# A change to a kernel

A Trainium2 kernel in raw Bass. Each change is traced through the code before it is run; then its result is given, and at the end why.

## The inputs

From the reference program:

~~~python
kernel_name = 'mk_decoder_preln_d1_seqx_r8_63d117'
~~~

The reference program's inputs, by name, type and shape:

~~~text
x: float32 [4, 512, 128]
ctx_1024: float32 [4, 77, 128]
L0_attn_wq: float32 [1024, 128]
L0_attn_wk: float32 [1024, 128]
L0_attn_wv: float32 [1024, 128]
L0_attn_wo: float32 [128, 1024]
L0_xattn_Wq: float32 [128, 128]
L0_xattn_bq: float32 [128]
L0_xattn_Wk: float32 [128, 128]
L0_xattn_bk: float32 [128]
L0_xattn_Wv: float32 [128, 128]
L0_xattn_bv: float32 [128]
L0_xattn_Wo: float32 [128, 128]
L0_xattn_bo: float32 [128]
L0_xattn_raw_thresholds: float32 [16, 1, 1]
L0_ffn_router_w: float32 [8, 128]
L0_ffn_experts_bias: float32 [8]
L0_ffn_w1: float32 [8, 128, 256]
L0_ffn_w3: float32 [8, 128, 256]
L0_ffn_w2: float32 [8, 256, 128]
L0_ffn_sw1: float32 [1, 128, 256]
L0_ffn_sw3: float32 [1, 128, 256]
L0_ffn_sw2: float32 [1, 256, 128]
~~~

## The kernel

This version passes the check below. Parts that the changes do not touch are left out, as marked.

~~~python
from contextlib import ExitStack
import concourse.bass as bass
from concourse import mybir
F32 = mybir.dt.float32
F32R = mybir.dt.float32r
U32 = mybir.dt.uint32
ALU = mybir.AluOpType
ACT = mybir.ActivationFunctionType
AX = mybir.AxisListType
P = 128
B, S, D = 4, 512, 128
NT = B * S // P
EPS = 1e-5
C, DH = 16, 64
GT = 32
POS = GT * C
HG = 8
PT = HG * GT
PARTS = B * S // PT
KB = POS // P
STEPS = HG * KB
LAG_ST, LAG_SM = 2, 8
XH, XD, XK = 16, 8, 77
XF = XH * XK
XC = (XF + P - 1) // P
XL = XF - (XC - 1) * P
E, HID = 8, 256
HC = (E + 1) * HID // P
def wait_for(eng, sem, count):
    if not (isinstance(count, int) and count <= 0):
        eng.wait_ge(sem, count)
class Chain:
    def __init__(self, eng, sem):
        self.eng, self.sem, self.count = eng, sem, 0
    def link(self, instruction):
        self.count += 1
        instruction.then_inc(self.sem, 1)
        return instruction
    def wait(self):
        self.eng.wait_ge(self.sem, self.count)
def normalize(dve, chain, x, stats, moments, rstd, work, xn, root_wanted, root_ready, xn_ready):
    for t in range(NT):
        chain.link(dve.bn_stats(stats[:, t, :], x[:, t, :]))
    chain.wait()
    for t in range(NT):
        chain.link(dve.bn_aggr(moments[:, t, :], stats[:, t, :]))
    chain.wait()
    var = work[:, 0, :]
    dve.tensor_scalar(var, moments[:, :, 1], EPS, None, ALU.add).then_inc(root_wanted, 1)
    dve.wait_ge(root_ready, 1)
    chain.link(dve.reciprocal(rstd[:, 0, :], work[:, 2, :]))
    chain.wait()
    chain.link(dve.tensor_tensor(work[:, 1, :], rstd[:, 0, :], rstd[:, 0, :], ALU.mult))
    chain.wait()
    chain.link(dve.tensor_tensor(work[:, 1, :], work[:, 1, :], var, ALU.mult))
    chain.wait()
    chain.link(dve.tensor_scalar(work[:, 1, :], work[:, 1, :], -0.5, 1.5, ALU.mult, ALU.add))
    chain.wait()
    chain.link(dve.tensor_tensor(rstd[:, 1, :], rstd[:, 0, :], work[:, 1, :], ALU.mult))
    chain.wait()
    for t in range(NT):
        last = dve.tensor_scalar(xn[:, t, :], x[:, t, :], moments[:, t, 0:1],
                                 rstd[:, 1, t:t + 1], ALU.subtract, ALU.mult)
    last.then_inc(xn_ready, 1)
def transpose_tokens(pe, xn, ident, banks, xn_ready, xnT_full, xnT_ready):
    pe.wait_ge(xn_ready, 1)
    for q in range(NT // 4):
        if q >= 2:
            pe.wait_ge(xnT_ready, q - 1)
        for i in range(4):
            last = pe.transpose(banks[:, q % 2, i * P:(i + 1) * P], xn[:, 4 * q + i, :], ident[:])
        last.then_inc(xnT_full, 1)
def round_tokens(act, banks, xnT_hi, xnT_full, xnT_hi_ready):
    for q in range(NT // 4):
        act.wait_ge(xnT_full, q + 1)
        act.activation(xnT_hi[:, q * 512:(q + 1) * 512], banks[:, q % 2, :], ACT.Copy).then_inc(xnT_hi_ready, 1)
def token_rests(dve, banks, xnT_hi, xnT_lo, xnT_hi_ready, xnT_ready):
    for q in range(NT // 4):
        cols = slice(q * 512, (q + 1) * 512)
        dve.wait_ge(xnT_hi_ready, q + 1)
        dve.tensor_tensor(xnT_lo[:, cols], banks[:, q % 2, :], xnT_hi[:, cols].bitcast(F32),
                          ALU.subtract).then_inc(xnT_ready, 1)
JOBS = {0: ("qk", 0), 1: ("qk", 1), 2: ("wo", 0), 3: ("wo", 1),
        **{s: ("qk", s - 2) for s in range(4, 18)},
        18: ("v", 0), 19: ("v", 1), 24: ("v", 2), 31: ("v", 3)}
def jobs_of(has_before, has_next):
    return {s: j for s, j in JOBS.items() if (has_before if j[0] == "wo" else has_next)}
FIRST_JOBS = [("qk", i) for i in range(C)] + [("v", i) for i in range(HG // 2)]
def jobs_before(part):
    return (part + 1) * len(FIRST_JOBS)
def self_attention(nc, sb, psum, sem, t):
    x = t["x"]
    xnT_hi, xnT_lo = sb("xnT_hi", [P, B * S], F32R), sb("xnT_lo", [P, B * S], F32R)
    w_hi = sb("wqk_hi", [P, 2, C, 2, DH], F32R)
    w_lo = sb("wqk_lo", [P, 2, C, 2, DH], F32R)
    wvT, woT = sb("wvT", [P, C * DH], F32), sb("woT", [P, C // 2, D], F32)
    qk = [sb(f"qk{s}", [P, 2, HG, C, GT], F32R) for s in range(2)]
    q_lo = [sb(f"q_lo{s}", [P, HG, C, GT], F32R) for s in range(2)]
    values = sb("values", [P, HG, KB, 2, DH], F32)
    probs = sb("probs", [P, 4, POS], F32)
    attn = sb("attn", [P, C // 2, PT], F32)
    diag = sb("diag", [P, 2, KB, P], F32R)
    neg_max = sb("neg_max", [P, 4, KB], F32)
    ln_sum, inv_sum = sb("ln_sum", [DH, POS], F32), sb("inv_sum", [DH, 2, POS], F32)
    x_part = sb("x_part", [P, PT], F32)
    ones_f, ones = sb("ones_f", [P, P], F32), sb("ones", [P, P], F32R)
    stats, moments = sb("stats", [P, NT, 6], F32), sb("moments", [P, NT, 2], F32)
    rstd, work = sb("rstd", [P, 2, NT], F32), sb("work", [P, 3, NT], F32)
    ident = t["ident"]
    w_raw = probs[:].rearrange("p a b -> p (a b)").rearrange("p (w c d) -> p w c d", w=2, c=C)
    xn = attn[:].rearrange("p a b -> p (a b)").rearrange("p (t d) -> p t d", t=NT)
    sc = psum("scores", [P, 2, POS], F32)
    st = psum("scoresT", [P, 2, POS], F32)
    ov = psum("out_and_sum", [P, 2, POS], F32)
    pj = psum("projected", [P, 2, POS], F32)
    x_loaded, w_loaded, wv_loaded = sem("x_loaded"), sem("w_loaded"), sem("wv_loaded")
    root_wanted, root_ready = sem("root_wanted"), sem("root_ready")
    dve_chain = sem("dve_chain")
    xn_ready, xnT_full, xnT_hi_ready, xnT_ready = sem("xn_ready"), sem("xnT_full"), sem("xnT_hi_ready"), sem("xnT_ready")
    w_hi_ready, w_ready, ones_ready = sem("w_hi_ready"), sem("w_ready"), sem("ones_ready")
    x_part_ready = sem("x_part_ready")
    job_full, hi_ready, qk_ready, v_ready = sem("job_full"), sem("hi_ready"), sem("qk_ready"), sem("v_ready")
    x_added = sem("x_added")
    sc_full, max_ready, diag_ready = sem("sc_full"), sem("max_ready"), sem("diag_ready")
    st_full, probs_ready = sem("st_full"), sem("probs_ready")
    ov_full, ln_ready, inv_ready, attn_ready = sem("ov_full"), sem("ln_ready"), sem("inv_ready"), sem("attn_ready")
    wo_full = sem("wo_full")
    def freed(job, part):
        kind, i = job
        if kind == "qk":
            return qk_ready, (part + 1) * C + i + 1
        if kind == "v":
            return v_ready, (part + 1) * (HG // 2) + i + 1
        return x_added, (part - 1) * 2 + i + 1
    def for_parts(eng, steps):
        steps(0, 0, False, True)
        with eng.Fori(0, (PARTS - 2) // 2) as r:
            steps(r * 2 + 1, 1, True, True)
            steps(r * 2 + 2, 0, True, True)
        steps(PARTS - 1, (PARTS - 1) % 2, True, False)
    with nc.Block() as block:
        @block.sync
        def _(sp):
            for q in range(4):
                sp.dma_start(x[:, 4 * q:4 * q + 4, :], t["x_in"][:, 4 * q:4 * q + 4, :]).then_inc(x_loaded, 16)
            sp.dma_start(ident[:], t["ident_in"]).then_inc(w_loaded, 16)
            sp.dma_start(w_raw[:, 0], t["wqT_in"]).then_inc(w_loaded, 16)
            sp.dma_start(w_raw[:, 1], t["wkT_in"]).then_inc(w_loaded, 16)
            sp.dma_start(wvT[:], t["wvT_in"]).then_inc(wv_loaded, 16)
            sp.dma_start(woT[:], t["woT_in"]).then_inc(wv_loaded, 16)
        @block.gpsimd
        def _(pool):
            pool.memset(ones_f[:], 1.0).then_inc(ones_ready, 1)
            pool.memset(values[:, :, :, 1, :], 1.0).then_inc(ones_ready, 1)
            pool.wait_ge(ones_ready, 2)
            pool.tensor_copy(ones[:], ones_f[:]).then_inc(ones_ready, 1)
            def part_of_x(part):
                at = bass.ds(part * PT, PT)
                pool.tensor_tensor(x_part[:], xnT_hi[:, at].bitcast(F32), xnT_lo[:, at].bitcast(F32),
                                   ALU.add).then_inc(x_part_ready, 1)
            def diagonal(g, gl):
                pool.wait_ge(max_ready, (g + 1) * KB)
                wait_for(pool, st_full, (g - 1) * KB)
                pool.tensor_tensor(diag[:, gl % 2], ident[:].rearrange("p (o d) -> p o d", o=1).broadcast_to([P, KB, P]),
                                   neg_max[:, gl % 4].rearrange("p (b o) -> p b o", o=1).broadcast_to([P, KB, P]),
                                   ALU.mult).then_inc(diag_ready, 1)
            def steps(part, slot, has_before, has_next):
                if has_next:
                    pool.wait_ge(v_ready, (part + 1) * (HG // 2))
                    part_of_x(part + 1)
                for gl in range(2, HG + 2 if has_next else HG):
                    diagonal(part * HG + gl, gl)
            pool.wait_ge(xnT_ready, 4)
            part_of_x(0)
            pool.wait_ge(w_loaded, 48)
            for g in range(2):
                diagonal(g, g)
            for_parts(pool, steps)
        @block.scalar
        def _(act):
            act.wait_ge(root_wanted, 1)
            act.activation(work[:, 2, :], work[:, 0, :], ACT.Sqrt).then_inc(root_ready, 1)
            act.wait_ge(w_loaded, 48)
            for w in range(2):
                act.activation(w_hi[:, w], w_raw[:, w].rearrange("p c (o d) -> p c o d", o=1).broadcast_to([P, C, 2, DH]),
                               ACT.Copy).then_inc(w_hi_ready, 1)
            round_tokens(act, pj, xnT_hi, xnT_full, xnT_hi_ready)
            def evacuate(job, slot, bank, part):
                kind, i = job
                if kind == "qk":
                    act.activation(qk[slot][:, :, :, i, :], pj[:, bank, :].rearrange("p (w g t) -> p w g t", w=2, g=HG),
                                   ACT.Copy).then_inc(hi_ready, 1)
                elif kind == "v":
                    act.activation(values[:, 2 * i:2 * i + 2, :, 0, :],
                                   pj[:, bank, :].rearrange("p (g b d) -> p g b d", g=2, b=KB),
                                   ACT.Copy).then_inc(v_ready, 1)
            def exponentials(m, ml):
                act.wait_ge(st_full, m + 1)
                act.activation(probs[:, ml % 4, :], st[:, ml % 2, :], ACT.Exp, scale=DH ** -0.5).then_inc(probs_ready, 1)
            def invert_sum(g, gl):
                act.wait_ge(ov_full, g + 1)
                act.activation(ln_sum[:], ov[DH:P, gl % 2, :], ACT.Ln).then_inc(ln_ready, 1)
                act.wait_ge(ln_ready, g + 1)
                act.activation(inv_sum[:, gl % 2, :], ln_sum[:], ACT.Exp, scale=-1.0).then_inc(inv_ready, 1)
            def steps(part, slot, has_before, has_next):
                jobs = jobs_of(has_before, has_next)
                order = list(jobs)
                for k in range(STEPS):
                    if k in jobs and jobs[k][0] != "wo":
                        act.wait_ge(job_full, jobs_before(part) + FIRST_JOBS.index(jobs[k]) + 1)
                        evacuate(jobs[k], 1 - slot, order.index(k) % 2, part)
                    if has_next or k + LAG_ST < STEPS:
                        exponentials(part * STEPS + k + LAG_ST, k + LAG_ST)
                    if k % KB == KB - 1:
                        invert_sum(part * HG + k // KB, k // KB)
            for n, job in enumerate(FIRST_JOBS):
                act.wait_ge(job_full, n + 1)
                evacuate(job, 0, n % 2, -1)
            for m in range(LAG_ST):
                exponentials(m, m)
            for_parts(act, steps)
        @block.vector
        def _(dve):
            chain = Chain(dve, dve_chain)
            dve.wait_ge(x_loaded, 64)
            normalize(dve, chain, x, stats, moments, rstd, work, xn, root_wanted, root_ready, xn_ready)
            for w in range(2):
                dve.wait_ge(w_hi_ready, w + 1)
                dve.tensor_tensor(w_lo[:, w], w_raw[:, w].rearrange("p c (o d) -> p c o d", o=1).broadcast_to([P, C, 2, DH]),
                                  w_hi[:, w].bitcast(F32), ALU.subtract).then_inc(w_ready, 1)
            token_rests(dve, pj, xnT_hi, xnT_lo, xnT_hi_ready, xnT_ready)
            def maximum(m, ml):
                dve.wait_ge(sc_full, m + 1)
                dve.tensor_reduce(neg_max[:, ml // KB % 4, ml % KB:ml % KB + 1], sc[:, ml % 2, :], AX.X, ALU.max,
                                  negate=True).then_inc(max_ready, 1)
            def rest(job, slot, bank, part):
                kind, i = job
                half = pj[:, bank, :].rearrange("p (w g t) -> p w g t", w=2, g=HG)
                if kind == "qk":
                    dve.wait_ge(hi_ready, (part + 1) * C + i + 1)
                    dve.tensor_tensor(q_lo[slot][:, :, i, :], half[:, 0], qk[slot][:, 0, :, i, :].bitcast(F32),
                                      ALU.subtract)
                    k_lo = qk[slot][DH:P, 1, :, i, :]
                    dve.tensor_tensor(k_lo, half[DH:P, 1], k_lo.bitcast(F32), ALU.subtract).then_inc(qk_ready, 1)
                elif kind == "wo":
                    dve.wait_ge(wo_full, (part - 1) * 2 + i + 1)
                    tile = bass.ds((part - 1) * 2 + i, 1)
                    dve.tensor_tensor(x[:, tile, :], x[:, tile, :], pj[:, bank, 0:D].rearrange("p (o d) -> p o d", o=1),
                                      ALU.add).then_inc(x_added, 1)
            def divide(g, gl):
                dve.wait_ge(inv_ready, g + 1)
                for odd in range(2):
                    view = lambda a: a.rearrange("p (c t) -> p c t", c=C)[:, odd::2, :]
                    out = dve.tensor_tensor(attn[DH * odd:DH * odd + DH, :, gl * GT:(gl + 1) * GT],
                                            view(ov[0:DH, gl % 2, :]), view(inv_sum[:, gl % 2, :]), ALU.mult)
                out.then_inc(attn_ready, 1)
            def steps(part, slot, has_before, has_next):
                jobs = jobs_of(has_before, has_next)
                order = list(jobs)
                for k in range(STEPS):
                    if has_next or k + LAG_SM < STEPS:
                        maximum(part * STEPS + k + LAG_SM, k + LAG_SM)
                    if k in jobs:
                        rest(jobs[k], 1 - slot, order.index(k) % 2, part)
                    if k % KB == KB - 1:
                        if k == KB - 1:
                            wait_for(dve, wo_full, part * 2)
                        divide(part * HG + k // KB, k // KB)
            for n, job in enumerate(FIRST_JOBS):
                rest(job, 0, n % 2, -1)
            for m in range(LAG_SM):
                maximum(m, m)
            for_parts(dve, steps)
            for i in range(2):
                rest(("wo", i), 0, i, PARTS)
        @block.tensor
        def _(pe):
            pe.wait_ge(w_loaded, 48)
            transpose_tokens(pe, xn, ident, pj, xn_ready, xnT_full, xnT_ready)
            def project(job, target, bank, free, part):
                kind, i = job
                if free is not None:
                    wait_for(pe, *free)
                if kind == "qk":
                    at = bass.ds(target * PT, PT)
                    for w in range(2):
                        out = pj[:, bank, w * PT:(w + 1) * PT]
                        hi = w_hi[:, w, i].rearrange("p o d -> p (o d)")
                        lo = w_lo[:, w, i].rearrange("p o d -> p (o d)")
                        pe.matmul(out, hi, xnT_hi[:, at], start=True, stop=False)
                        pe.matmul(out, hi, xnT_lo[:, at], start=False, stop=False)
                        last = pe.matmul(out, lo, xnT_hi[:, at], start=False, stop=True)
                elif kind == "v":
                    if i == 0:
                        pe.wait_ge(x_part_ready, target + 1)
                    wv = wvT[:].rearrange("p (b j d) -> p b j d", b=KB, j=4)
                    for e in range(2):
                        gl = 2 * i + e
                        for j in range(4):
                            last = pe.matmul(pj[GT * j:GT * j + GT, bank, e * 256:(e + 1) * 256],
                                             x_part[:, gl * GT:(gl + 1) * GT], wv[:, :, j, :], start=True, stop=True)
                else:
                    pe.wait_ge(attn_ready, (target + 1) * HG)
                    for c in range(C // 2):
                        last = pe.matmul(pj[:, bank, 0:D], attn[:, c, i * P:(i + 1) * P], woT[:, c, :],
                                         start=(c == 0), stop=(c == C // 2 - 1))
                    last.then_inc(wo_full, 1)
                    return
                last.then_inc(job_full, 1)
            def scores(m, ml, slot):
                b, g = ml % KB, ml // KB % HG
                wait_for(pe, max_ready, m - 1)
                flat = lambda w: qk[slot][:, w, g].rearrange("p c t -> p (c t)")
                pe.matmul(sc[:, ml % 2, :], flat(0)[:, b * P:(b + 1) * P], flat(1), start=True, stop=True)\
                  .then_inc(sc_full, 1)
            def weighted(m, ml, g):
                b, gl = ml % KB, ml // KB
                pe.wait_ge(probs_ready, m + 1)
                if b == 0:
                    wait_for(pe, attn_ready, g - 1)
                last = pe.matmul(ov[:, gl % 2, :], values[:, gl, b].rearrange("p o d -> p (o d)"),
                                 probs[:, ml % 4, :], start=(b == 0), stop=(b == KB - 1))
                if b == KB - 1:
                    last.then_inc(ov_full, 1)
            def scores_t_of(part, k, slot):
                b = k % KB
# ... lines 327 to 333 left out
                if b == 0:
                    pe.wait_ge(diag_ready, part * HG + k // KB + 1)
                pe.matmul(out, ones[:], diag[:, k // KB % 2].rearrange("p b q -> p (b q)"), start=False, stop=True)\
                  .then_inc(st_full, 1)
            def steps(part, slot, has_before, has_next):
                jobs = jobs_of(has_before, has_next)
                order = list(jobs)
                for k in range(STEPS):
                    if k == 0:
                        pe.wait_ge(v_ready, (part + 1) * (HG // 2))
                    weighted(part * STEPS + k, k, part * HG + k // KB)
                    if has_next or k + LAG_ST < STEPS:
                        scores_t_of(part, k + LAG_ST, slot)
                    if has_next or k + LAG_SM < STEPS:
                        ahead = k + LAG_SM
                        if ahead == STEPS:
                            pe.wait_ge(qk_ready, (part + 2) * C)
                        scores(part * STEPS + ahead, ahead, slot if ahead < STEPS else 1 - slot)
                    if k in jobs:
                        n = order.index(k)
                        free = (freed(jobs[order[n - 2]], part) if n >= 2 else
                                freed(("v", HG // 2 - 2 + n), part - 1))
                        target = part - 1 if jobs[k][0] == "wo" else part + 1
                        project(jobs[k], target, n % 2, free, part)
            pe.wait_ge(w_ready, 2)
            pe.wait_ge(xnT_ready, 4)
            pe.wait_ge(wv_loaded, 32)
            for n, job in enumerate(FIRST_JOBS):
                project(job, 0, n % 2, freed(FIRST_JOBS[n - 2], -1) if n >= 2 else None, -1)
            pe.wait_ge(qk_ready, C)
            pe.wait_ge(ones_ready, 3)
            for m in range(LAG_SM):
                scores(m, m, 0)
# ... lines 367 to 371 left out
PREP = [("v", 0, (0,)), ("v", 1, (1,)), ("v", 2, (2,)), ("q", 0, (0,)), ("wo", 0, (1,)),
        ("max", 0, (0, 1, 2)), ("max", 1, (0, 1, 2)), ("max", 2, (0, 1, 2)), ("max", 3, (0, 1, 2)), ("turn", 0, (0,))]
V_CHUNKS = [range(0, 4), range(4, 8), range(8, XC)]
MAX_HEADS = [range(0, 6), range(6, 12), range(12, 16)]
# ... lines 376 to 378 left out
        for kind, i, banks in PREP:
# ... lines 380 to 386 left out
PLAN = prepare_plan()
def rows_of(j):
    return P if j < XC - 1 else XL
def cross_attention(nc, sb, psum, sem, t):
    x, ident = t["x"], t["ident"]
    xn = sb("xn2", [P, NT, D], F32)
    xnT_hi, xnT_lo = sb("xnT2_hi", [P, B * S], F32R), sb("xnT2_lo", [P, B * S], F32R)
    stats, moments = sb("stats2", [P, NT, 6], F32), sb("moments2", [P, NT, 2], F32)
    rstd, work = sb("rstd2", [P, 2, NT], F32), sb("work2", [P, 3, NT], F32)
# ... lines 396 to 419 left out
    ov, z = psum("out2", [P, S], F32), psum("sum2", [P, S], F32)
    w_in, c_in, h_in, rep_in = sem("xw_loaded"), sem("ctx_loaded"), sem("heads_loaded"), sem("rep_loaded")
    root_wanted, root_ready, dve_chain = sem("root_wanted2"), sem("root_ready2"), sem("dve_chain2")
    xn_ready, xnT_full, xnT_hi_ready, xnT_ready = sem("xn_ready2"), sem("xnT_full2"), sem("xnT_hi_ready2"), sem("xnT_ready2")
    w_hi_ready, w_ready, head_row_ready = sem("xw_hi_ready"), sem("xw_ready"), sem("head_row_ready")
# ... lines 425 to 435 left out
    with nc.Block() as block:
        @block.sync
        def _(sp):
            for dst, src in ((wqT, "xwqT_in"), (wkT, "xwkT_in"), (wvT, "xwvT_in"), (woT, "xwoT_in"), (bias, "xbias_in")):
                sp.dma_start(dst[:], t[src]).then_inc(w_in, 16)
            sp.dma_start(ctxT[:], t["ctxT_in"]).then_inc(c_in, 16)
            sp.dma_start(thr[:, 0:1], t["thr_in"]).then_inc(c_in, 16)
            sp.dma_start(head_row[:], t["head_row_in"]).then_inc(h_in, 16)
            sp.dma_start(head_col[:], t["head_col_in"]).then_inc(h_in, 16)
            sp.dma_start(bo[:], t["bo_in"].partition_broadcast(P)).then_inc(h_in, 16)
            sp.dma_start(own_head[:], t["own_head_in"]).then_inc(h_in, 16)
            for b in range(B):
                src = t["ctxT_in"][:, b, :].rearrange("p (o k) -> p o k", o=1).broadcast_to([P, XH, XK])
                sp.dma_start(ctx_rep[:, b, :].rearrange("p (h k) -> p h k", h=XH), src).then_inc(rep_in, 16)
        @block.gpsimd
        def _(pool):
            def keys(b, part):
                w, half = part // 2, slice(8 * (part % 2), 8 * (part % 2) + 8)
                src, dst = ((k_hi, keys_hi), (k_lo, keys_lo))[w]
                pool.tensor_tensor(dst[:, b % 2, half, :],
                                   src[:, b, :].bitcast(F32).rearrange("p (o k) -> p o k", o=1).broadcast_to([P, 8, XK]),
                                   head_col[:, half].rearrange("p (h o) -> p h o", o=1).broadcast_to([P, 8, XK]),
                                   ALU.mult).then_inc(keys_ready, 1)
            pool.wait_ge(h_in, 64)
            pool.wait_ge(k_split, 1)
            for part in range(4):
                keys(0, part)
            pool.wait_ge(xn_ready, 1)
            pool.tensor_tensor(x[:], x[:], bo[:].rearrange("p (o d) -> p o d", o=1).broadcast_to([P, NT, D]),
                               ALU.add).then_inc(bo_added, 1)
            for b in range(B):
                for j in range(XC):
                    n, r = b * XC + j, rows_of(j)
                    if 1 <= j < 5 and b + 1 < B:
                        keys(b + 1, j - 1)
                    pool.wait_ge(e_ready, n + 1)
                    wait_for(pool, chunk_done, n - 2)
                    pool.tensor_tensor(p[0:r, n % 3], e[0:r, n % 3], mask[0:r, n % 3], ALU.mult).then_inc(p_ready, 1)
        @block.scalar
        def _(act):
            act.wait_ge(thr_done, 2)
            act.activation(thr[:, 3:4], thr[:, 2:3], ACT.Exp).then_inc(thr_step, 1)
            act.wait_ge(thr_step, 1)
            act.activation(thr[:, 4:5], thr[:, 3:4], ACT.Ln, bias=1.0).then_inc(thr_step, 1)
            act.wait_ge(root_wanted, 1)
            act.activation(work[:, 2, :], work[:, 0, :], ACT.Sqrt).then_inc(root_ready, 1)
            act.wait_ge(w_in, 80)
            act.activation(wq_hi[:], wqT[:], ACT.Copy).then_inc(w_hi_ready, 1)
            act.wait_ge(h_in, 64)
            act.activation(head_row_r[:], head_row[:], ACT.Copy).then_inc(head_row_ready, 1)
            act.wait_ge(k_ready, 1)
            act.activation(k_hi[:], k_all[:], ACT.Copy).then_inc(k_hi_ready, 1)
            act.wait_ge(setup_read, 1)
            round_tokens(act, pb, xnT_hi, xnT_full, xnT_hi_ready)
            def q_high(n, b):
                act.wait_ge(prep_full, n + 1)
                act.activation(q_hi[:, b % 2, :], pb[:, 0, :], ACT.Identity, bias=bias[:, 0:1]).then_inc(q_hi_ready, 1)
            for round_ in range(-1, B):
                if round_ >= 0:
                    for j in range(XC):
                        n, r = round_ * XC + j, rows_of(j)
                        if j == 4 and round_ + 1 < B:
                            q_high(index["q", 0, round_ + 1], round_ + 1)
                        act.wait_ge(shifted, n + 1)
                        wait_for(act, p_ready, n - 2)
                        act.activation(e[0:r, n % 3], sc[0:r, n % 3], ACT.Exp, scale=XD ** -0.5).then_inc(e_ready, 1)
                    act.wait_ge(num_ready, round_ + 1)
                    act.activation(out_T[:], num[:], ACT.Identity, bias=bias[:, 2:3]).then_inc(outT_ready, 1)
                else:
                    q_high(index["q", 0, 0], 0)
        @block.vector
        def _(dve):
            chain = Chain(dve, dve_chain)
            dve.wait_ge(c_in, 32)
            chain.link(dve.tensor_scalar(thr[:, 1:2], thr[:, 0:1], -1.0, None, ALU.mult))
            dve.tensor_reduce(ctx_sum[:], ctxT[:], AX.X, ALU.add).then_inc(sum_ready, 1)
            chain.wait()
            dve.tensor_tensor(thr[:, 2:3], thr[:, 0:1], thr[:, 1:2], ALU.min).then_inc(thr_done, 1)
# ... lines 514 to 518 left out
            chain.wait()
            dve.tensor_scalar(thr[:, 0:1], thr[:, 1:2], XD ** 0.5, None, ALU.mult).then_inc(thr_done, 1)
            dve.wait_ge(first_full, 1)
            dve.wait_ge(w_in, 80)
            dve.tensor_scalar(k_all[:].rearrange("p b k -> p (b k)"), pb[:, 0, 0:B * XK], bias[:, 1:2], None,
                              ALU.add).then_inc(k_ready, 1)
            dve.tensor_copy(v_sum[:], pb[:, 1, 0:B])
            dve.wait_ge(w_hi_ready, 1)
            dve.tensor_tensor(wq_lo[:], wqT[:], wq_hi[:].bitcast(F32), ALU.subtract).then_inc(w_ready, 1)
            dve.wait_ge(k_ready, 1)
            dve.wait_ge(k_hi_ready, 1)
            dve.tensor_tensor(k_lo[:], k_all[:], k_hi[:].bitcast(F32), ALU.subtract).then_inc(k_split, 1)
            dve.wait_ge(thr_full, 1)
            dve.tensor_copy(thr_col[:, 0:XC - 1], pb[:, 2, 0:XC - 1])
# ... lines 533 to 563 left out
            def finish(b):
# ... lines 565 to 570 left out
                dve.scalar_tensor_tensor(out=num[:], in0=none[:], scalar=v_sum[:, b:b + 1], in1=ov[:],
                                         op0=ALU.mult, op1=ALU.add).then_inc(group_read, 1)
                chain.wait()
                chain.link(dve.reciprocal(inv[:], total[:]))
                chain.wait()
                dve.wait_ge(group_read, b + 1)
                dve.tensor_tensor(num[:], num[:], inv[:], ALU.mult).then_inc(num_ready, 1)
            for n, kind, i, b, banks, _ in prep_of(-1):
                read(n, kind, i, b, banks)
# ... lines 580 to 596 left out
        def _(pe):
# ... lines 598 to 601 left out
            pe.matmul(pb[:, 0, 0:B * XK], wkT[:], ctxT[:].rearrange("p b k -> p (b k)"), start=True, stop=True)
            pe.matmul(pb[:, 1, 0:B], wvT[:], ctx_sum[:], start=True, stop=True).then_inc(first_full, 1)
            pe.wait_ge(thr_done, 3)
            for j in range(XC):
# ... lines 606 to 660 left out
            def weighted(b, j):
                n, r = b * XC + j, rows_of(j)
                pe.wait_ge(p_ready, n + 1)
                if j == 0:
                    wait_for(pe, group_read, b)
                pe.matmul(ov[:], vals[0:r, b % 2, j, :], p[0:r, n % 3, :], start=(j == 0), stop=(j == XC - 1))
                last = pe.matmul(z[:], own_head[0:r, j, :], p[0:r, n % 3, :], start=(j == 0), stop=(j == XC - 1))
                last.then_inc(chunk_done, 1)
# ... lines 669 to 685 left out
def mixture(nc, sb, psum, sem, t):
    x, ident = t["x"], t["ident"]
    xn = sb("xn3", [P, NT, D], F32)
    xnT_hi, xnT_lo = sb("xnT3_hi", [P, B * S], F32R), sb("xnT3_lo", [P, B * S], F32R)
    stats, moments = sb("stats3", [P, NT, 6], F32), sb("moments3", [P, NT, 2], F32)
    rstd, work = sb("rstd3", [P, 2, NT], F32), sb("work3", [P, 3, NT], F32)
# ... lines 692 to 704 left out
    root_wanted, root_ready, dve_chain = sem("root_wanted3"), sem("root_ready3"), sem("dve_chain3")
    xn_ready, xnT_full, xnT_hi_ready, xnT_ready = sem("xn_ready3"), sem("xnT_full3"), sem("xnT_hi_ready3"), sem("xnT_ready3")
# ... lines 707 to 710 left out
    NE = E + 1
    with nc.Block() as block:
        @block.sync
        def _(sp):
            sp.dma_start(router[:], t["router_in"]).then_inc(router_in, 16)
            sp.dma_start(route_bias[:], t["route_bias_in"].partition_broadcast(P)).then_inc(router_in, 16)
            sp.dma_start(expert_no[:], t["expert_no_in"].partition_broadcast(P)).then_inc(router_in, 16)
            for w in range(2):
                sp.dma_start(up[:, 0:E, w, :], t[f"up{w}_in"]).then_inc(up_in, 16)
                sp.dma_start(up[:, E, w, :], t[f"shared{w}_in"]).then_inc(up_in, 16)
            sp.dma_start(down[:, 0:2 * E, :], t["down_in"]).then_inc(w_in, 16)
            sp.dma_start(down[:, 2 * E:HC, :], t["shared_down_in"]).then_inc(w_in, 16)
            with sp.Fori(0, B) as b:
                sp.wait_ge(y_added, (b + 1) * NE)
                sp.dma_start(t["out"][:, bass.ds(b * 4, 4), :], x[:, bass.ds(b * 4, 4), :]).then_inc(stored, 16)
            sp.wait_ge(stored, 16 * B)
        @block.gpsimd
        def _(pool):
            pass
        @block.scalar
        def _(act):
            act.wait_ge(root_wanted, 1)
            act.activation(work[:, 2, :], work[:, 0, :], ACT.Sqrt).then_inc(root_ready, 1)
            act.wait_ge(router_in, 48)
            act.activation(router_hi[:], router[:], ACT.Copy).then_inc(router_hi_ready, 1)
            act.wait_ge(up_in, 64)
            for n in range(NE):
                act.activation(up_hi[:, n], up[:, n], ACT.Copy).then_inc(up_hi_ready, 1)
            round_tokens(act, g, xnT_hi, xnT_full, xnT_hi_ready)
            act.wait_ge(gap_ready, 1)
            act.activation(gap_e[:, 0, :], gap[:], ACT.Exp).then_inc(gap_e_ready, 1)
            with act.Fori(0, B) as b:
                for c in range(HC):
                    n = b * HC + c
                    act.wait_ge(gu_full, n + 1)
                    act.activation(gate[:, c % 3, :], g[:, c % 3, :], ACT.Silu).then_inc(gate_ready, 1)
# ... lines 747 to 856 left out
def build(nc, t):
    with ExitStack() as all_:
        t["x"] = all_.enter_context(nc.sbuf_tensor("x_res", [P, NT, D], F32))
        t["ident"] = all_.enter_context(nc.sbuf_tensor("ident", [P, P], F32))
        for layer in (self_attention, cross_attention, mixture):
            with ExitStack() as own:
                layer(nc, lambda n, s, d: own.enter_context(nc.sbuf_tensor(n, s, d)),
                      lambda n, s, d: own.enter_context(nc.psum_tensor(n, s, d)),
                      lambda n: all_.enter_context(nc.semaphore(n)), t)
def kernel(**inputs):
# ... lines 867 to 869 left out
    def get(name):
        return np.asarray(inputs[name])
# ... lines 872 to 902 left out
    for name, a in arrays.items():
        a = np.ascontiguousarray(a)
        feeds[f"in_{name}"] = a
        t[f"{name}_in"] = nc.dram_tensor(f"in_{name}", a.shape, F32, kind="ExternalInput").ap()
    by_tile = "b (t p) d -> p (b t) d"
    t["x_in"] = t["x_in"].rearrange(by_tile, p=P)
    t["out"] = nc.dram_tensor("out", (B, S, D), F32, kind="ExternalOutput").ap().rearrange(by_tile, p=P)
# ... lines 910 to 913 left out
~~~

## The check

Each version is built for the chip and then run in the instruction-level simulator with its race detector on. The run must end, and the outputs must be finite and agree with the reference within bounds. A version can fail by a data race, a semaphore race, a deadlock, NaN or inf, wrong values, a read of memory that it has not written, or a refusal by the build. The simulator fills memory that was never written with NaN and refuses most reads of bytes that still belong to an earlier tile.

## Change 1, to the kernel above

~~~diff
--- before.py
+++ after.py
@@ -20,6 +20,7 @@
 KB = POS // P
 STEPS = HG * KB
 LAG_ST, LAG_SM = 2, 8
+VL = DH + 2
 XH, XD, XK = 16, 8, 77
 XF = XH * XK
 XC = (XF + P - 1) // P
@@ -38,7 +39,7 @@
         return instruction
     def wait(self):
         self.eng.wait_ge(self.sem, self.count)
-def normalize(dve, chain, x, stats, moments, rstd, work, xn, root_wanted, root_ready, xn_ready):
+def statistics(dve, chain, x, stats, moments, rstd, work, root_wanted, root_ready):
     for t in range(NT):
         chain.link(dve.bn_stats(stats[:, t, :], x[:, t, :]))
     chain.wait()
@@ -58,6 +59,8 @@
     chain.wait()
     chain.link(dve.tensor_tensor(rstd[:, 1, :], rstd[:, 0, :], work[:, 1, :], ALU.mult))
     chain.wait()
+def normalize(dve, chain, x, stats, moments, rstd, work, xn, root_wanted, root_ready, xn_ready):
+    statistics(dve, chain, x, stats, moments, rstd, work, root_wanted, root_ready)
     for t in range(NT):
         last = dve.tensor_scalar(xn[:, t, :], x[:, t, :], moments[:, t, 0:1],
                                  rstd[:, 1, t:t + 1], ALU.subtract, ALU.mult)
@@ -80,35 +83,40 @@
         dve.wait_ge(xnT_hi_ready, q + 1)
         dve.tensor_tensor(xnT_lo[:, cols], banks[:, q % 2, :], xnT_hi[:, cols].bitcast(F32),
                           ALU.subtract).then_inc(xnT_ready, 1)
-JOBS = {0: ("qk", 0), 1: ("qk", 1), 2: ("wo", 0), 3: ("wo", 1),
-        **{s: ("qk", s - 2) for s in range(4, 18)},
-        18: ("v", 0), 19: ("v", 1), 24: ("v", 2), 31: ("v", 3)}
+JOBS = {0: ("xt", 0), 1: ("xt", 1), 2: ("wo", 0), 3: ("wo", 1),
+        **{s: ("qk", s - 4) for s in range(4, 20)},
+        20: ("v", 0), 21: ("v", 1), 24: ("v", 2), 31: ("v", 3)}
+FIRST_JOBS = [j for j in JOBS.values() if j[0] != "wo"]
 def jobs_of(has_before, has_next):
     return {s: j for s, j in JOBS.items() if (has_before if j[0] == "wo" else has_next)}
-FIRST_JOBS = [("qk", i) for i in range(C)] + [("v", i) for i in range(HG // 2)]
 def jobs_before(part):
     return (part + 1) * len(FIRST_JOBS)
 def self_attention(nc, sb, psum, sem, t):
     x = t["x"]
-    xnT_hi, xnT_lo = sb("xnT_hi", [P, B * S], F32R), sb("xnT_lo", [P, B * S], F32R)
+    xn = sb("xn_part", [P, PT // P, D], F32)
+    xT_hi, xT_lo = sb("xT_hi", [P, PT], F32R), sb("xT_lo", [P, PT], F32R)
+    x_part = sb("x_part", [P, PT], F32)
     w_hi = sb("wqk_hi", [P, 2, C, 2, DH], F32R)
     w_lo = sb("wqk_lo", [P, 2, C, 2, DH], F32R)
     wvT, woT = sb("wvT", [P, C * DH], F32), sb("woT", [P, C // 2, D], F32)
     qk = [sb(f"qk{s}", [P, 2, HG, C, GT], F32R) for s in range(2)]
     q_lo = [sb(f"q_lo{s}", [P, HG, C, GT], F32R) for s in range(2)]
-    values = sb("values", [P, HG, KB, 2, DH], F32)
-    probs = sb("probs", [P, 4, POS], F32)
+    v_hi = sb("v_hi", [P, HG, KB, 2, DH], F32R)
+    v_lo = sb("v_lo", [P, HG, KB, VL], F32R)
+    probs = sb("probs", [P, 2, POS], F32)
+    p_hi, p_lo = sb("p_hi", [P, 4, POS], F32R), sb("p_lo", [P, 4, POS], F32R)
     attn = sb("attn", [P, C // 2, PT], F32)
     diag = sb("diag", [P, 2, KB, P], F32R)
     neg_max = sb("neg_max", [P, 4, KB], F32)
-    ln_sum, inv_sum = sb("ln_sum", [DH, POS], F32), sb("inv_sum", [DH, 2, POS], F32)
-    x_part = sb("x_part", [P, PT], F32)
-    ones_f, ones = sb("ones_f", [P, P], F32), sb("ones", [P, P], F32R)
-    stats, moments = sb("stats", [P, NT, 6], F32), sb("moments", [P, NT, 2], F32)
-    rstd, work = sb("rstd", [P, 2, NT], F32), sb("work", [P, 3, NT], F32)
+    turned_spread = sb("turned_spread", [P, POS], F32)
+    turned, spread = turned_spread[0:DH, :], turned_spread[DH:P, :]
+    inv_sum = sb("inv_sum", [DH, POS // 32], F32)
+    ones = sb("ones", [P, P], F32R)
+    moments, rstd = sb("moments", [P, NT, 2], F32), sb("rstd", [P, 2, NT], F32)
+    stats = probs[:, 0, 0:NT * 6].rearrange("p (t n) -> p t n", n=6)
+    work = probs[:, 1, 0:NT * 3].rearrange("p (n t) -> p n t", t=NT)
     ident = t["ident"]
-    w_raw = probs[:].rearrange("p a b -> p (a b)").rearrange("p (w c d) -> p w c d", w=2, c=C)
-    xn = attn[:].rearrange("p a b -> p (a b)").rearrange("p (t d) -> p t d", t=NT)
+    w_raw = attn[:].rearrange("p a b -> p (a b)").rearrange("p (w c d) -> p w c d", w=2, c=C)
     sc = psum("scores", [P, 2, POS], F32)
     st = psum("scoresT", [P, 2, POS], F32)
     ov = psum("out_and_sum", [P, 2, POS], F32)
@@ -116,17 +124,19 @@
     x_loaded, w_loaded, wv_loaded = sem("x_loaded"), sem("w_loaded"), sem("wv_loaded")
     root_wanted, root_ready = sem("root_wanted"), sem("root_ready")
     dve_chain = sem("dve_chain")
-    xn_ready, xnT_full, xnT_hi_ready, xnT_ready = sem("xn_ready"), sem("xnT_full"), sem("xnT_hi_ready"), sem("xnT_ready")
+    xn_ready, xT_hi_ready, xT_ready = sem("xn_ready"), sem("xT_hi_ready"), sem("xT_ready")
     w_hi_ready, w_ready, ones_ready = sem("w_hi_ready"), sem("w_ready"), sem("ones_ready")
     x_part_ready = sem("x_part_ready")
-    job_full, hi_ready, qk_ready, v_ready = sem("job_full"), sem("hi_ready"), sem("qk_ready"), sem("v_ready")
+    job_full, hi_ready, qk_ready, v_hi_ready, v_ready = sem("job_full"), sem("hi_ready"), sem("qk_ready"), sem("v_hi_ready"), sem("v_ready")
     x_added = sem("x_added")
     sc_full, max_ready, diag_ready = sem("sc_full"), sem("max_ready"), sem("diag_ready")
-    st_full, probs_ready = sem("st_full"), sem("probs_ready")
-    ov_full, ln_ready, inv_ready, attn_ready = sem("ov_full"), sem("ln_ready"), sem("inv_ready"), sem("attn_ready")
+    st_full, p_hi_ready, p_lo_ready = sem("st_full"), sem("p_hi_ready"), sem("p_lo_ready")
+    ov_full, div_step, inv_ready, attn_ready = sem("ov_full"), sem("div_step"), sem("inv_ready"), sem("attn_ready")
     wo_full = sem("wo_full")
     def freed(job, part):
         kind, i = job
+        if kind == "xt":
+            return xT_ready, (part + 1) * (PT // P) + i + 1
         if kind == "qk":
             return qk_ready, (part + 1) * C + i + 1
         if kind == "v":
@@ -150,14 +160,17 @@
             sp.dma_start(woT[:], t["woT_in"]).then_inc(wv_loaded, 16)
         @block.gpsimd
         def _(pool):
-            pool.memset(ones_f[:], 1.0).then_inc(ones_ready, 1)
-            pool.memset(values[:, :, :, 1, :], 1.0).then_inc(ones_ready, 1)
-            pool.wait_ge(ones_ready, 2)
-            pool.tensor_copy(ones[:], ones_f[:]).then_inc(ones_ready, 1)
-            def part_of_x(part):
-                at = bass.ds(part * PT, PT)
-                pool.tensor_tensor(x_part[:], xnT_hi[:, at].bitcast(F32), xnT_lo[:, at].bitcast(F32),
-                                   ALU.add).then_inc(x_part_ready, 1)
+            pool.memset(ones[:].bitcast(F32), 1.0).then_inc(ones_ready, 1)
+            pool.memset(v_hi[:, :, :, 1, :].bitcast(F32), 1.0).then_inc(ones_ready, 1)
+            pool.memset(v_lo[:, :, :, DH:VL].bitcast(F32), 0.0).then_inc(ones_ready, 1)
+            def whole_tokens(target):
+                pool.wait_ge(xT_ready, (target + 1) * (PT // P))
+                pool.tensor_tensor(x_part[:], xT_hi[:].bitcast(F32), xT_lo[:].bitcast(F32), ALU.add)\
+                    .then_inc(x_part_ready, 1)
+            def low_probs(m, ml):
+                pool.wait_ge(p_hi_ready, m + 1)
+                pool.tensor_tensor(p_lo[:, ml % 4], probs[:, ml % 2], p_hi[:, ml % 4].bitcast(F32),
+                                   ALU.subtract).then_inc(p_lo_ready, 1)
             def diagonal(g, gl):
                 pool.wait_ge(max_ready, (g + 1) * KB)
                 wait_for(pool, st_full, (g - 1) * KB)
@@ -165,16 +178,20 @@
                                    neg_max[:, gl % 4].rearrange("p (b o) -> p b o", o=1).broadcast_to([P, KB, P]),
                                    ALU.mult).then_inc(diag_ready, 1)
             def steps(part, slot, has_before, has_next):
-                if has_next:
-                    pool.wait_ge(v_ready, (part + 1) * (HG // 2))
-                    part_of_x(part + 1)
-                for gl in range(2, HG + 2 if has_next else HG):
-                    diagonal(part * HG + gl, gl)
-            pool.wait_ge(xnT_ready, 4)
-            part_of_x(0)
+                for k in range(STEPS):
+                    if has_next or k + LAG_ST < STEPS:
+                        low_probs(part * STEPS + k + LAG_ST, k + LAG_ST)
+                    if k == 2 and has_next:
+                        whole_tokens(part + 1)
+                    if k % KB == KB - 1 and (has_next or k + LAG_SM < STEPS):
+                        gl = (k + LAG_SM) // KB
+                        diagonal(part * HG + gl, gl)
+            whole_tokens(0)
             pool.wait_ge(w_loaded, 48)
             for g in range(2):
                 diagonal(g, g)
+            for m in range(LAG_ST):
+                low_probs(m, m)
             for_parts(pool, steps)
         @block.scalar
         def _(act):
@@ -184,24 +201,22 @@
             for w in range(2):
                 act.activation(w_hi[:, w], w_raw[:, w].rearrange("p c (o d) -> p c o d", o=1).broadcast_to([P, C, 2, DH]),
                                ACT.Copy).then_inc(w_hi_ready, 1)
-            round_tokens(act, pj, xnT_hi, xnT_full, xnT_hi_ready)
             def evacuate(job, slot, bank, part):
                 kind, i = job
-                if kind == "qk":
+                if kind == "xt":
+                    act.activation(xT_hi[:, i * P:(i + 1) * P], pj[:, bank, 0:P], ACT.Copy).then_inc(xT_hi_ready, 1)
+                elif kind == "qk":
                     act.activation(qk[slot][:, :, :, i, :], pj[:, bank, :].rearrange("p (w g t) -> p w g t", w=2, g=HG),
                                    ACT.Copy).then_inc(hi_ready, 1)
                 elif kind == "v":
-                    act.activation(values[:, 2 * i:2 * i + 2, :, 0, :],
+                    act.activation(v_hi[:, 2 * i:2 * i + 2, :, 0, :],
                                    pj[:, bank, :].rearrange("p (g b d) -> p g b d", g=2, b=KB),
-                                   ACT.Copy).then_inc(v_ready, 1)
+                                   ACT.Copy).then_inc(v_hi_ready, 1)
             def exponentials(m, ml):
                 act.wait_ge(st_full, m + 1)
-                act.activation(probs[:, ml % 4, :], st[:, ml % 2, :], ACT.Exp, scale=DH ** -0.5).then_inc(probs_ready, 1)
-            def invert_sum(g, gl):
-                act.wait_ge(ov_full, g + 1)
-                act.activation(ln_sum[:], ov[DH:P, gl % 2, :], ACT.Ln).then_inc(ln_ready, 1)
-                act.wait_ge(ln_ready, g + 1)
-                act.activation(inv_sum[:, gl % 2, :], ln_sum[:], ACT.Exp, scale=-1.0).then_inc(inv_ready, 1)
+                wait_for(act, p_lo_ready, m - 1)
+                act.activation(probs[:, ml % 2, :], st[:, ml % 2, :], ACT.Exp, scale=DH ** -0.5)
+                act.activation(p_hi[:, ml % 4, :], st[:, ml % 2, :], ACT.Exp, scale=DH ** -0.5).then_inc(p_hi_ready, 1)
             def steps(part, slot, has_before, has_next):
                 jobs = jobs_of(has_before, has_next)
                 order = list(jobs)
@@ -211,8 +226,6 @@
                         evacuate(jobs[k], 1 - slot, order.index(k) % 2, part)
                     if has_next or k + LAG_ST < STEPS:
                         exponentials(part * STEPS + k + LAG_ST, k + LAG_ST)
-                    if k % KB == KB - 1:
-                        invert_sum(part * HG + k // KB, k // KB)
             for n, job in enumerate(FIRST_JOBS):
                 act.wait_ge(job_full, n + 1)
                 evacuate(job, 0, n % 2, -1)
@@ -223,12 +236,19 @@
         def _(dve):
             chain = Chain(dve, dve_chain)
             dve.wait_ge(x_loaded, 64)
-            normalize(dve, chain, x, stats, moments, rstd, work, xn, root_wanted, root_ready, xn_ready)
+            statistics(dve, chain, x, stats, moments, rstd, work, root_wanted, root_ready)
+            def tokens(target):
+                for i in range(PT // P):
+                    tile = bass.ds(target * (PT // P) + i, 1)
+                    last = dve.tensor_scalar(xn[:, i, :], x[:, tile, :].rearrange("p o d -> p (o d)"),
+                                             moments[:, tile, 0:1].rearrange("p o e -> p (o e)"),
+                                             rstd[:, 1, tile], ALU.subtract, ALU.mult)
+                last.then_inc(xn_ready, 1)
+            tokens(0)
             for w in range(2):
                 dve.wait_ge(w_hi_ready, w + 1)
                 dve.tensor_tensor(w_lo[:, w], w_raw[:, w].rearrange("p c (o d) -> p c o d", o=1).broadcast_to([P, C, 2, DH]),
                                   w_hi[:, w].bitcast(F32), ALU.subtract).then_inc(w_ready, 1)
-            token_rests(dve, pj, xnT_hi, xnT_lo, xnT_hi_ready, xnT_ready)
             def maximum(m, ml):
                 dve.wait_ge(sc_full, m + 1)
                 dve.tensor_reduce(neg_max[:, ml // KB % 4, ml % KB:ml % KB + 1], sc[:, ml % 2, :], AX.X, ALU.max,
@@ -236,7 +256,19 @@
             def rest(job, slot, bank, part):
                 kind, i = job
                 half = pj[:, bank, :].rearrange("p (w g t) -> p w g t", w=2, g=HG)
-                if kind == "qk":
+                if kind == "xt":
+                    cols = slice(i * P, (i + 1) * P)
+                    dve.wait_ge(xT_hi_ready, (part + 1) * (PT // P) + i + 1)
+                    dve.tensor_tensor(xT_lo[:, cols], pj[:, bank, 0:P], xT_hi[:, cols].bitcast(F32),
+                                      ALU.subtract).then_inc(xT_ready, 1)
+                elif kind == "v":
+                    dve.wait_ge(v_hi_ready, (part + 1) * (HG // 2) + i + 1)
+                    flat = lambda a: a.rearrange("p g b d -> p (g b) d")
+                    dve.tensor_tensor(flat(v_lo[:, 2 * i:2 * i + 2, :, 0:DH]),
+                                      pj[:, bank, :].rearrange("p (n d) -> p n d", d=DH),
+                                      flat(v_hi[:, 2 * i:2 * i + 2, :, 0, :]).bitcast(F32),
+                                      ALU.subtract).then_inc(v_ready, 1)
+                elif kind == "qk":
                     dve.wait_ge(hi_ready, (part + 1) * C + i + 1)
                     dve.tensor_tensor(q_lo[slot][:, :, i, :], half[:, 0], qk[slot][:, 0, :, i, :].bitcast(F32),
                                       ALU.subtract)
@@ -247,49 +279,70 @@
                     tile = bass.ds((part - 1) * 2 + i, 1)
                     dve.tensor_tensor(x[:, tile, :], x[:, tile, :], pj[:, bank, 0:D].rearrange("p (o d) -> p o d", o=1),
                                       ALU.add).then_inc(x_added, 1)
-            def divide(g, gl):
+            def divide_first(g, gl):
+                done = g * 3
+                dve.wait_ge(ov_full, g + 1)
+                dve.transpose(turned, ov[DH:P, gl % 2, :]).then_inc(div_step, 1)
+                dve.wait_ge(div_step, done + 1)
+                dve.reciprocal(inv_sum[:], turned.rearrange("p (n r) -> p n r", r=32)[:, :, 0]).then_inc(div_step, 1)
+                dve.wait_ge(div_step, done + 2)
+                dve.tensor_copy(spread.rearrange("p (n r) -> p n r", r=32),
+                                inv_sum[:].rearrange("p (n o) -> p n o", o=1).broadcast_to([DH, POS // 32, 32]))\
+                   .then_inc(div_step, 1)
+            def divide_last(g, gl):
+                dve.wait_ge(div_step, g * 3 + 3)
+                dve.transpose(turned, spread).then_inc(inv_ready, 1)
                 dve.wait_ge(inv_ready, g + 1)
                 for odd in range(2):
                     view = lambda a: a.rearrange("p (c t) -> p c t", c=C)[:, odd::2, :]
                     out = dve.tensor_tensor(attn[DH * odd:DH * odd + DH, :, gl * GT:(gl + 1) * GT],
-                                            view(ov[0:DH, gl % 2, :]), view(inv_sum[:, gl % 2, :]), ALU.mult)
+                                            view(ov[0:DH, gl % 2, :]), view(turned), ALU.mult)
                 out.then_inc(attn_ready, 1)
             def steps(part, slot, has_before, has_next):
                 jobs = jobs_of(has_before, has_next)
                 order = list(jobs)
+                if has_next:
+                    tokens(part + 1)
                 for k in range(STEPS):
                     if has_next or k + LAG_SM < STEPS:
                         maximum(part * STEPS + k + LAG_SM, k + LAG_SM)
+                    if k % KB == 0 and (k > 0 or has_before):
+                        if k == KB:
+                            wait_for(dve, wo_full, part * 2)
+                        divide_last(part * HG + k // KB - 1, (k // KB - 1) % HG)
                     if k in jobs:
                         rest(jobs[k], 1 - slot, order.index(k) % 2, part)
                     if k % KB == KB - 1:
-                        if k == KB - 1:
-                            wait_for(dve, wo_full, part * 2)
-                        divide(part * HG + k // KB, k // KB)
+                        divide_first(part * HG + k // KB, k // KB)
             for n, job in enumerate(FIRST_JOBS):
                 rest(job, 0, n % 2, -1)
             for m in range(LAG_SM):
                 maximum(m, m)
             for_parts(dve, steps)
+            divide_last(PARTS * HG - 1, HG - 1)
             for i in range(2):
                 rest(("wo", i), 0, i, PARTS)
         @block.tensor
         def _(pe):
             pe.wait_ge(w_loaded, 48)
-            transpose_tokens(pe, xn, ident, pj, xn_ready, xnT_full, xnT_ready)
             def project(job, target, bank, free, part):
                 kind, i = job
                 if free is not None:
                     wait_for(pe, *free)
-                if kind == "qk":
-                    at = bass.ds(target * PT, PT)
+                if kind == "xt":
+                    pe.wait_ge(xn_ready, target + 1)
+                    last = pe.transpose(pj[:, bank, 0:P], xn[:, i, :], ident[:])
+                elif kind == "qk":
+                    if i == 0:
+                        pe.wait_ge(xT_ready, (target + 1) * (PT // P))
+                        pe.wait_ge(w_ready, 2)
                     for w in range(2):
                         out = pj[:, bank, w * PT:(w + 1) * PT]
                         hi = w_hi[:, w, i].rearrange("p o d -> p (o d)")
                         lo = w_lo[:, w, i].rearrange("p o d -> p (o d)")
-                        pe.matmul(out, hi, xnT_hi[:, at], start=True, stop=False)
-                        pe.matmul(out, hi, xnT_lo[:, at], start=False, stop=False)
-                        last = pe.matmul(out, lo, xnT_hi[:, at], start=False, stop=True)
+                        pe.matmul(out, hi, xT_hi[:], start=True, stop=False)
+                        pe.matmul(out, hi, xT_lo[:], start=False, stop=False)
+                        last = pe.matmul(out, lo, xT_hi[:], start=False, stop=True)
                 elif kind == "v":
                     if i == 0:
                         pe.wait_ge(x_part_ready, target + 1)
@@ -314,12 +367,15 @@
                 pe.matmul(sc[:, ml % 2, :], flat(0)[:, b * P:(b + 1) * P], flat(1), start=True, stop=True)\
                   .then_inc(sc_full, 1)
             def weighted(m, ml, g):
-                b, gl = ml % KB, ml // KB
-                pe.wait_ge(probs_ready, m + 1)
+                b, gl = ml % KB, ml // KB % HG
+                pe.wait_ge(p_hi_ready, m + 1)
                 if b == 0:
                     wait_for(pe, attn_ready, g - 1)
-                last = pe.matmul(ov[:, gl % 2, :], values[:, gl, b].rearrange("p o d -> p (o d)"),
-                                 probs[:, ml % 4, :], start=(b == 0), stop=(b == KB - 1))
+                hi = v_hi[:, gl, b].rearrange("p o d -> p (o d)")
+                pe.matmul(ov[:, gl % 2, :], hi, p_hi[:, ml % 4, :], start=(b == 0), stop=False)
+                pe.matmul(ov[0:VL, gl % 2, :], v_lo[:, gl, b], p_hi[:, ml % 4, :], start=False, stop=False)
+                pe.wait_ge(p_lo_ready, m + 1)
+                last = pe.matmul(ov[:, gl % 2, :], hi, p_lo[:, ml % 4, :], start=False, stop=(b == KB - 1))
                 if b == KB - 1:
                     last.then_inc(ov_full, 1)
             def scores_t_of(part, k, slot):
@@ -355,8 +411,6 @@
                                 freed(("v", HG // 2 - 2 + n), part - 1))
                         target = part - 1 if jobs[k][0] == "wo" else part + 1
                         project(jobs[k], target, n % 2, free, part)
-            pe.wait_ge(w_ready, 2)
-            pe.wait_ge(xnT_ready, 4)
             pe.wait_ge(wv_loaded, 32)
             for n, job in enumerate(FIRST_JOBS):
                 project(job, 0, n % 2, freed(FIRST_JOBS[n - 2], -1) if n >= 2 else None, -1)
~~~

### Trace

**Step 1. Hunks in order.**
- `VL = 66` is new. `normalize` is split into `statistics` and the final scaling.
- `JOBS` gains `xt` at steps 0 and 1. `qk` moves to steps 4-19, `v` to 20, 21, 24 and 31. `FIRST_JOBS` has 22 entries.
- Buffers: `xn_part`, `xT_hi/lo`, `v_hi/lo`, a two-slot `probs`, four-slot `p_hi/p_lo`, `turned_spread` and a small `inv_sum`. `stats` and `work` alias `probs`; `w_raw` aliases `attn`.
- Semaphores: `xT_*`, `v_hi_ready`, `p_hi_ready`, `p_lo_ready` and `div_step` are new.
- Pool: memsets through bitcast, `whole_tokens`, `low_probs`, and `diagonal` spread over the steps.
- ACT: `xt` evacuation, two Exps per step, no `invert_sum`.
- DVE: `tokens`, new `rest` kinds, `divide_first` and `divide_last`.
- PE: `xt` transposes, three matmuls in `weighted`, moved waits.

**Step 2. Does SBUF hold it?** Bytes per partition:
- `x_res` and `ident` 8704; `xn`, `xT_hi`, `xT_lo`, `x_part` 4096; `w_hi/lo` 32768; `wvT/woT` 8192; running total 53760.
- `qk` 65536, `q_lo` 32768: 152064. `v_hi` 16384, `v_lo` 8448: 176896.
- `probs` 4096, `p_hi/lo` 16384, `attn` 8192, `diag` 4096: 209664.
- `neg_max` 64, `turned_spread` 2048, `inv_sum` 64, `ones` 512, `moments` and `rstd` 256: 212608.

The Trainium skill's SBUF page leaves about 208 KiB, which is 212992. There are a few hundred bytes to spare at most. PSUM stays at four two-bank tensors.

**Step 3. Aliases.** `w_raw` needs 2·16·64 = 2048 elements and `attn` has 8·256 = 2048. The first `attn` write is `divide_last(0)` on DVE, after DVE waited `w_hi_ready` 2 and issued both `w_lo` reads. `stats` takes 96 elements of `probs` slot 0 and `work` 48 of slot 1. ACT first overwrites them after `st_full` 1, downstream of DVE's maxima. Of what `statistics` writes, `tokens` reads only `moments` and `rstd`, behind `chain.wait()`.

**Step 4. Token path.** `tokens(0)` raises `xn_ready` to 1; `tokens(part + 1)` raises it to part+2, exactly what PE waits for with target part+1. At part 6 it reads tiles 14 and 15, while `wo` adds into 10 and 11, so no residual is normalised after its update. Can `xn` be overwritten before its old transpose? DVE already passed `xT_hi_ready` for that transpose in the previous part.

ACT overwrites `xT_hi` after the new `xt` job's `job_full`. PE finishes matmuls in program order, so the old qk reads are over. The old pool read is over too, because the old v jobs waited `x_part_ready`. `x_part` is rewritten after `xT_ready` reaches 2(part+2), again later than the old v matmuls.

**Step 5. Job banks.** The first part has 22 jobs and a middle part 24, both even, so `v2` and `v3` end in banks 0 and 1. The next job 0 waits `freed(("v", 2), part-1)` = 4·part+3, the right bank. The last part has only `wo` at n=0,1 and waits 31 and 32, both reached. For n≥2 `freed` names the job two earlier; `xt` gives 2(part+1)+i+1, matching its increments.

**Step 6. Values.** Job v0 at step 20 overwrites groups 0,1 while PE is on group 5. v1 at 21 takes 2,3; v2 at 24 takes 4,5 with PE on group 6; v3 at 31 takes 6,7, and `weighted` of step 31 precedes `project` in the PE stream. The flattened views merge: `v_lo` steps 4·66 and 66, `v_hi` 512 and 128. The next part waits `v_ready` 4(part+1), now incremented after the low half.

**Step 7. Probability slots.** For m=4: ACT waits `st_full` 5 and `p_lo_ready` 3, so pool finished m=2 in `probs` slot 0. `p_hi` slot 0 was read by `weighted(0)`; `scores_t` for m=4 is issued behind `weighted(2)`. Pool's `p_lo` write is behind `p_hi_ready` 5, hence behind the same matmuls. The unincremented `probs` Exp precedes the incremented one on ACT's FIFO. PE rewrites `st` for m only after `weighted(m-2)` waited `p_hi_ready` m-1, after both Exps. Part of `scores_t_of` is left out and unchanged.

**Step 8. Can pool's order deadlock?** At k=2 pool runs `low_probs(4)` and then `whole_tokens`, needing the step 0 and 1 `xt` jobs, which precede any PE wait for p_lo(5). At k=3 it runs `low_probs(5)`, then `diagonal` for gl=11//4=2, waiting `max_ready` 12 and `st_full` 4. Score 11 comes at PE step 3, which needs only p_lo(3). PE needs `diag_ready` 3 at step 6. At k=31 gl=9. The last part stops at k=23 with gl=7. No cycle.

**Step 9. Division.** Rows 64-127 of `ov` all hold the sum. Block transpose gives `turned[32a+r, 32n+c]` = sum at 32n+r. Column 0 goes through reciprocal into `[64,16]`; `spread` repeats it 32 times; the second transpose yields 1/sum at 32n+c in each row. `div_step` rises by three per group, with waits 3g+1, 3g+2 and 3g+3.

`divide_last(g)` always precedes `divide_first(g+1)`. At k=0 it handles gl=(-1)%8=7, before `wo` needs `attn_ready` 8·part. At k=4 it waits `wo_full` 2·part before overwriting group 0. Group 7 of the final part has its own call. PE reuses the bank after `attn_ready` g-1, covering every DVE read. PE at step 4g-4 does not need the divide that DVE does there, so no mutual wait arises.

**Step 10. `weighted` accumulation.** The first matmul clears and writes all 128 rows. The `VL` one writes rows 0-65 with bits already set; rows 64,65 receive zero from `v_lo[:, :, :, DH:VL]`. The third adds hi·lo including ones·p_lo. Only lo·lo is dropped, which is small.

**Step 11. Operand legality.** The Vector tensor_tensor ops take one PSUM and one SBUF input, or two SBUF inputs starting at partition 0. Pool touches no PSUM. `ones`, the ones half of `v_hi` and the pad of `v_lo` are written by memset through an F32 bitcast, where the old `ones` used a converting copy. The values 1.0 and 0.0 survive rounding, and PE waits `ones_ready` 3. Whether the builder demands an F32R producer, the Trainium skill does not say. `tokens` uses register-held slices for pointer scalars; their shapes are `[P,1]`. Both remain build risks.

**Step 12. Weighing.** No race, cycle or wrong index was found. The riskiest new access is the reuse of `turned` and the `ov` bank across the split divide, closed by `dve.wait_ge(div_step, g * 3 + 3)` and `wait_for(pe, attn_ready, g - 1)`. The remaining doubt is a build refusal over the bitcast memsets or the narrow space margin. The forecast is a pass.

Verdict before the run: it passes the check (chance of passing: 79 in 100).

### Result

The version failed with a data race.

~~~text
RaceCondition: Single-core race (core 0)
WRITE(turned_spread) without proper synchronization with prior op READ(turned_spread) which is DVE instruction #1001, but this WRITE is only synchronized with DVE instructions through #1000.
Prior Instruction I-3029 : DVE TensorTensor wait:S[inv_ready]>=62 out=[dt.float32@attn_set+160:[[2048, 64], [256, 8], [1, 32]]] in=[dt.float32@out_and_sum_set+512:[[1024, 64], [64, 8], [1, 32]], dt.float32@turned_spread_set:[[512, 64], [64, 8], [1, 32]]] op=AluOpType.mult 
Current Instruction I-3032 : DVE StreamTranspose wait:S[ov_full]>=63 out=[dt.float32@turned_spread_set:[[512, 64], [1, 512]]] in=[dt.float32@out_and_sum_set+65536:[[1024, 64], [1, 512]]]  update:S[div_step]++1
~~~

## Trying a fix

The READ is I-3029, the `odd` 0 multiply of `divide_last(61)`: it waits `inv_ready` 62 and writes `attn` at 160 = 5·32. The WRITE is I-3032, the first transpose of `divide_first(62)`, waiting only `ov_full` 63. PE's group 62 waited `attn_ready` 61, so that count covers the multiplies of group 60, not 61. DVE's issue order does not finish the reads. Earlier groups are followed by `maximum` calls whose handshakes cover them; in the last part these end at k=23, while `divide_last(61)` runs at k=24. The change set this off by putting both transposes into the one `turned`. A repair can supply `attn_ready` g before `divide_first(g)` writes `turned`; there it also covers group 63. The other `turned`, `spread` and `inv_sum` reuses are ordered by `div_step` or `inv_ready`.

~~~diff
--- before.py
+++ after.py
@@ -283,4 +283,5 @@
                 done = g * 3
                 dve.wait_ge(ov_full, g + 1)
+                wait_for(dve, attn_ready, g)
                 dve.transpose(turned, ov[DH:P, gl % 2, :]).then_inc(div_step, 1)
                 dve.wait_ge(div_step, done + 1)
~~~

`divide_last(g - 1)` raises `attn_ready` to g on its second multiply, which DVE issues before `divide_first(g)`, so the wait is satisfiable and covers both reads of `turned`. Group 0 has count 0 and waits for nothing. No space or new count is added. The fault lay near the end of self-attention, so a race in its tail, a later-layer fault or a numerical error could still be hidden; those layers are otherwise unchanged, which favours a pass. Chance of passing: 86 in 100.

The patched version passed the check.

The run confirms that `wait_for(dve, attn_ready, g)` removes the reported race and that no later fault shows in the check; the patched version was not run on a chip. The patch cures the fault: its count covers both multiplies of group g-1 and no later work. It gives up only the overlap of those reads with the first transpose of `divide_first(g)`. The same line serves group 63, and no other place needs mending.

## Why change 1 failed

A compute instruction's write to a buffer needs a wait or an explicit drain that covers the last read of it by another compute instruction, even where both are on one engine: DVE order alone does not supply it. The rule comes from the message.

Before the change, `inv_sum` had two slots, `gl % 2`. ACT wrote the slot of group g after `ov_full` g+1, and PE had waited `attn_ready` g-1 for it, which covers group g-2, the slot's previous reader. With one `turned`, the previous reader is group g-1, and the same count is one short.

The Trainium skill's VectorE page warns of a same-engine read-after-write; this pair is a write after a read, so harm on a chip is unclear.

The trace in hindsight. The forecast was wrong. Step 9 states "`divide_last(g)` always precedes `divide_first(g+1)`", which is issue order, and takes it as enough. Its `attn_ready` g-1 is right for the `ov` bank, whose last reader is group g-2, but that count leaves out group g-1's reads of `turned`. Step 12 names the reuse of `turned` as the riskiest access but cites `dve.wait_ge(div_step, g * 3 + 3)`. That wait orders the copy into `spread` before the second transpose; it says nothing of the multiplies that read `turned` afterwards.

The last part, traced by hand, would have shown it: `k + LAG_SM < STEPS` ends the maxima at 23, and nothing DVE waits on after the multiplies of k=24 and up to the transpose of k=27 depends on them. The patched version adds that dependence.

To carry over. When a change adds a reused buffer or gives one fewer slots, find for each overwrite a wait or an explicit drain that covers the last read of that slot, also where one engine does both; a wait may cover it through other work. Repeat this for the final part, where such other work may drop out.
